# A change to a kernel

A Trainium2 kernel in Tile. Each change is traced through the code before it is run; then its result is given, and at the end why.

## The inputs

From the reference program:

~~~python
kernel_name = 'mk_gnn_resnorm_d4_gnn_r16_8f65f5'
~~~

The reference program's inputs, by name, type and shape:

~~~text
x: float32 [6250, 256]
src: int32 [106250]
dst: int32 [106250]
edge_type_16: int32 [106250]
edge_type_32: int32 [106250]
edge_weight1: float32 [106250, 1]
L0_gnn_W_l: float32 [256, 256]
L0_gnn_b_l: float32 [256]
L0_gnn_W_r: float32 [256, 256]
L0_gnn_gamma: float32 [256]
L0_gnn_beta: float32 [256]
L1_gnn_relvectors: float32 [16, 256]
L1_gnn_w_ih: float32 [768, 256]
L1_gnn_w_hh: float32 [768, 256]
L1_gnn_b_ih: float32 [768]
L1_gnn_b_hh: float32 [768]
L2_gnn_bases: float32 [8, 256, 256]
L2_gnn_w_comp: float32 [32, 8]
L3_gnn_W_qkv: float32 [256, 768]
L3_gnn_W_o: float32 [256, 256]
L3_gnn_ln1_g: float32 [256]
L3_gnn_ln1_b: float32 [256]
L3_gnn_W_i: float32 [256, 1024]
L3_gnn_W_out2: float32 [1024, 256]
L3_gnn_ln2_g: float32 [256]
L3_gnn_ln2_b: float32 [256]
~~~

## The kernel

This version passes the check below. Parts that the changes do not touch are left out, as marked.

~~~python
from contextlib import ExitStack
import numpy as np
import concourse.bass as bass
import concourse.tile as tile
from concourse import mybir
from concourse._compat import with_exitstack
F32 = mybir.dt.float32
F32R = mybir.dt.float32r
BF16 = mybir.dt.bfloat16
I32 = mybir.dt.int32
AF = mybir.ActivationFunctionType
ALU = mybir.AluOpType
# ... lines 13 to 18 stand in the diff
NP = N + 128
K = 15
LB = 48
STEP = 128 * K - LB
G = -(-E // STEP)
NSORT = 1 << 17
LASTK = -(-(E - STEP * (G - 1) + LB) // 128)
BIG = 1.0e30
CHECKED = "clamped or a node number"
def _kg(g):
    return K if g < G - 1 else LASTK
def _bc(ap, p=128):
    return bass.AP(tensor=ap.tensor, offset=ap.offset, ap=[[0, p]] + [list(s) for s in ap.ap[1:]])
class _Gnn:
    def __init__(self, ctx, tc, a):
        self.ctx, self.tc, self.nc, self.a = ctx, tc, tc.nc, a
    def setup(self):
        nc, a = self.nc, self.a
        cp = self.cp = self.ctx.enter_context(self.tc.tile_pool(name="const", bufs=1))
        dp = self.ctx.enter_context(self.tc.tile_pool(name="dram", bufs=1, space=DRAM))
        self.t1 = dp.tile([N + G * 128, 2 * D], F32, name="t1")
        self.t2 = dp.tile([NP, D], F32, name="t2")
        self.kv = dp.tile([NP, 2 * D], F32, name="kv")
        self.xq = dp.tile([NP, 4 * D], F32, name="xq")
# ... lines 43 to 45 left out
        xs = self.xstack = ExitStack()
        ep = self.ep = xs.enter_context(self.tc.tile_pool(name="early", bufs=1))
        src = self.src = ep.tile([128, G, K], I32, name="src")
        nc.sync.dma_start(src[:, 0:2], a["srcA"][:, 0:2])
        nc.sync.dma_start(src[:, 2:], a["srcA"][:, 2:])
        ngi = self.ngi = cp.tile([128, G + 1], I32, name="ngi")
        nc.scalar.dma_start(ngi, _bc(a["ng"]))
        rel = self.rel = ep.tile([128, G, K], F32, name="rel")
        iof = self.iof = cp.tile([128, 128], F32, name="iof")
        nc.gpsimd.iota(iof, pattern=[[1, 128]], base=0, channel_multiplier=0, allow_small_or_imprecise_dtypes=True)
# ... lines 56 to 58 left out
        nc.vector.tensor_tensor(self.ident, iof, iop, ALU.is_equal)
# ... lines 60 to 62 left out
        raw = cp.tile([128, G + 1], F32, name="raw")
        nc.vector.tensor_copy(raw, ngi)
        nc.vector.tensor_tensor_scan(ngf, raw, raw, 0.0, ALU.max, ALU.max)
        nc.vector.tensor_copy(ngi, ngf)
        cnt = self.cnt = cp.tile([128, G], F32, name="cnt")
        nc.vector.tensor_tensor(cnt, ngf[:, 1:], ngf[:, 0:G], ALU.subtract)
        self.msk = cp.tile([128, G], F32, name="msk")
        nc.vector.tensor_tensor(self.msk, iop[:, 0:G], cnt, ALU.is_lt)
        with self.tc.tile_pool(name="setup", bufs=1) as sp:
            dst = sp.tile([128, G, K], I32, name="dst")
            nc.scalar.dma_start(dst, a["dstA"])
            nc.vector.tensor_copy(rel, dst)
            nc.vector.tensor_tensor(rel, rel, ngf[:, 0:G, None].to_broadcast([128, G, K]), ALU.subtract)
        rows = self.rows = cp.tile([128, G], I32, name="rows")
        with self.tc.tile_pool(name="setup2", bufs=1) as sp:
            rf = sp.tile([128, G], F32, name="rf")
            df = sp.tile([128, G], F32, name="df")
            nc.gpsimd.iota(df, pattern=[[128, G]], base=N, channel_multiplier=1, allow_small_or_imprecise_dtypes=True)
            nc.vector.tensor_tensor(rf, ngf[:, 0:G], iop[:, 0:G], ALU.add)
            nc.vector.tensor_tensor(rf, rf, df, ALU.subtract)
# ... lines 83 to 97 stand in the diff
        r0 = g * n
        n = min(n, NP - r0)
        for t in (self.t1, self.t2, self.kv, self.xq):
            for c in range(0, t.shape[1], 2 * D):
                w = min(2 * D, t.shape[1] - c)
                nc.sync.dma_start(t[r0:r0 + n, c:c + w], self.z[0:n, 0:w])
        if g == 0:
            nc.sync.dma_start(self.a["out"][N:NP], self.z[:, 0:D])
    def node0(self, g):
        return self.nc.values_load(self.ngi[0:1, g:g + 1], engines=SP, min_val=0, max_val=N,
                                   skip_runtime_bounds_check_because=CHECKED)
    def gather(self, out, table, idx):
        return self.nc.gpsimd.indirect_dma_start(out=out, out_offset=None, in_=table,
                                                 in_offset=bass.IndirectOffsetOnAxis(ap=idx, axis=0))
# ... lines 112 to 131 left out
    def layer0(self, background):
# ... lines 133 to 135 left out
        with ExitStack() as ctx:
            pool = lambda n, b, **k: ctx.enter_context(tc.tile_pool(name=n, bufs=b, **k))
# ... lines 138 to 143 left out
            nc.scalar.dma_start(blb, _bc(a["bl"]))
# ... lines 145 to 150 left out
            outT = self.xg.rearrange("p g (h n) -> p g h n", h=2)
            sums = wp.tile([128, 2, G], F32, name="sums")
            c = 0
            for g in range(G):
                nr = self.node0(g)
                xt = wk.tile([128, 2, 128], F32, name="xt")
                nc.sync.dma_start(xt, a["xT"].rearrange("(h p) n -> p h n", p=128)[:, :, bass.ds(nr, 128)])
                pa = ps.tile([128, D + 1], F32, name="pa")
                for j in range(_kg(g)):
# ... lines 160 to 163 left out
                    nc.vector.tensor_scalar(S, self.iof, self.rel[:, g, j:j + 1], None, ALU.is_equal)
                    nc.tensor.matmul(pa, S, t, start=j == 0, stop=j == _kg(g) - 1)
# ... lines 166 to 174 left out
                nc.scalar.copy(mT, pt)
                po = ps.tile([128, D], F32, name="po")
                for h in range(2):
                    nc.tensor.matmul(po, xt[:, h], W[:, 2 + h], start=h == 0, stop=False)
                for h in range(2):
                    nc.tensor.matmul(po, mT[:, h], W[:, h], start=False, stop=h == 1)
                ob = wk.tile([128, D], F32, name="ob")
                nc.vector.tensor_tensor(ob, po, blb, ALU.add)
# ... lines 183 to 189 left out
                on = wk.tile([128, D], F32, name="on")
# ... lines 191 to 226 left out
            for q in range(G // B3):
                rT = wk.tile([128, 2, B3, 128], F32, name="rT", bufs=3)
# ... lines 229 to 231 left out
                ys = wk.tile([128, B3, D], F32, name="ys", bufs=3)
                mvs = sm.tile([128, B3, 2], F32, name="mvs")
                for i in range(B3):
                    g = q * B3 + i
                    nr = self.node0(g)
                    xr = wk.tile([128, D], F32, name="xr", bufs=8)
                    nc.sync.dma_start(xr, a["x"][bass.ds(nr, 128), :])
# ... lines 239 to 247 left out
                for i in range(B3):
                    g = q * B3 + i
                    xg = self.xg[:, g]
                    nc.vector.tensor_scalar(xg, ys[:, i], mvs[:, i, 0:1], mvs[:, i, 1:2], ALU.subtract, ALU.mult)
                    hl = wk.tile([128, 2, D], F32R, name="hl", bufs=6)
                    nc.scalar.copy(hl[:, 0], xg)
                    nc.vector.tensor_tensor(hl[:, 1], xg, hl[:, 0].bitcast(F32), ALU.subtract)
                    st = nc.gpsimd.indirect_dma_start(
                        out=self.t1, out_offset=bass.IndirectOffsetOnAxis(ap=self.rows[:, g:g + 1], axis=0),
# ... lines 257 to 260 left out
    def layer1(self):
        nc, tc, a = self.nc, self.tc, self.a
        with ExitStack() as ctx:
            pool = lambda n, b, **k: ctx.enter_context(tc.tile_pool(name=n, bufs=b, **k))
# ... lines 265 to 273 left out
            typ = wp.tile([128, G, K], I32, name="typ")
# ... lines 275 to 283 left out
            nc.scalar.copy(RW[0:16, 0:512], prw[0:16])
            nc.scalar.copy(RW[0:16, 512:768], prn[0:16, 0])
# ... lines 286 to 296 left out
            for g in range(G):
                nr = self.node0(g)
                kg = _kg(g)
                oh = wk.tile([128, K, 16], BF16, name="oh")
                nc.vector.tensor_tensor(oh, self.iof[:, None, 0:16].to_broadcast([128, K, 16]),
                                        typ[:, g, :, None].to_broadcast([128, K, 16]), ALU.is_equal)
                pa = ps.tile([128, D], F32, name="pa", bufs=2)
                pc = ps.tile([16, 128], F32, name="pc")
                for j in range(kg):
# ... lines 306 to 312 left out
                    nc.vector.tensor_scalar(S, self.iof, self.rel[:, g, j:j + 1], None, ALU.is_equal)
                    Sb = sp.tile([128, 128], BF16, name="Sb")
                    nc.vector.tensor_scalar(Sb, self.iof, self.rel[:, g, j:j + 1], None, ALU.is_equal)
                    for h in range(2):
                        nc.tensor.matmul(pa, S, t[:, h].bitcast(F32R), start=j == 0 and h == 0,
                                         stop=j == kg - 1 and h == 1)
                    nc.tensor.matmul(pc, oh[:, j], Sb, start=j == 0, stop=j == kg - 1)
                red = wk.tile([128, D], F32, name="red")
                nc.scalar.copy(red, pa)
                ct = cts[g % 2]
                nc.scalar.copy(ct[0:16], pc)
                h_ = self.xg[:, g]
# ... lines 325 to 330 left out
                nc.scalar.copy(T, pt)
# ... lines 332 to 351 left out
                nc.vector.tensor_tensor(y, h_, n_, ALU.subtract)
# ... lines 353 to 356 left out
                nc.vector.tensor_scalar(h_, y, mv[:, 0:1], mv[:, 1:2], ALU.subtract, ALU.mult)
                nc.sync.dma_start(self.t2[bass.ds(nr, 128), :], h_)
                self.pickers(g, ps, wk)
    def windows(self):
        nc = self.nc
        w = self.win = self.ep.tile([128, G, K], F32, name="win")
        self.wini = self.ep.tile([1, G, K], I32, name="wini")
        with self.tc.tile_pool(name="winp", bufs=1) as sp:
            wi = sp.tile([128, G, K], I32, name="wi")
            nc.scalar.dma_start(wi, _bc(self.a["first"]))
            nc.vector.tensor_copy(w, wi)
            nc.vector.tensor_tensor(w, w, self.ngf[:, 0:G, None].to_broadcast([128, G, K]), ALU.subtract)
            nc.vector.tensor_scalar(w, w, 0.0, 128.0, ALU.max, ALU.min)
            nc.vector.tensor_copy(self.wini, w[0:1])
            nc.vector.tensor_tensor(w, self.rel, w, ALU.subtract)
    def layer2(self):
        nc, tc, a = self.nc, self.tc, self.a
        self.windows()
        with ExitStack() as ctx:
            pool = lambda n, b, **k: ctx.enter_context(tc.tile_pool(name=n, bufs=b, **k))
# ... lines 377 to 384 stand in the diff
            nc.scalar.dma_start(wgt, a["wgtA"])
            wc = wp.tile([32, 8], F32, name="wc")
            nc.scalar.dma_start(wc, a["wcomp"])
            wc3 = wp.tile([32, 3, 8], BF16, name="wc3")
            for i in range(3):
                nc.vector.tensor_copy(wc3[:, i], wc)
                nc.vector.tensor_tensor(wc, wc, wc3[:, i], ALU.subtract)
            b2 = wp.tile([128, D], F32, name="b2")
# ... lines 393 to 463 stand in the diff
        with tc.tile_pool(name="sort", bufs=1) as sp, tc.tile_pool(name="sortp", bufs=2, space=PSUM) as pp:
            buf = [sp.tile([128, W], F32, name=f"sort{i}") for i in range(2)]
            ints = [b.bitcast(I32) for b in buf]
            nc.scalar.dma_start(ints[0], a["srcS"])
            nc.scalar.dma_start(ints[1], a["dstS"])
            nc.vector.tensor_scalar(ints[0], ints[0], 13, 0x40000000, ALU.logical_shift_left, ALU.bitwise_or)
            nc.vector.tensor_tensor(ints[0], ints[0], ints[1], ALU.bitwise_or)
            pi = sp.tile([128, 1], I32, name="pi")
            nc.gpsimd.iota(pi, pattern=[[0, 1]], base=0, channel_multiplier=1)
            bit = sp.tile([128, 7], I32, name="bit")
# ... lines 474 to 483 left out
            yield
# ... lines 485 to 491 left out
            def transpose():
                for q in range(W // 512):
# ... lines 494 to 496 left out
                    nc.scalar.copy(buf[1 - cur][:, q * 512:(q + 1) * 512], pt.rearrange("p a b -> p (a b)"))
            for k in range(1, 18):
# ... lines 499 to 510 left out
                yield
                m = k - 1
                if k > 10:
                    transpose()
                    cur = 1 - cur
                    yield
                    while m >= 7:
# ... lines 518 to 520 left out
                        yield
                    transpose()
                    cur = 1 - cur
                    yield
                while m >= 0:
# ... lines 526 to 528 left out
                    yield
            edge = sp.tile([1, LB], I32, name="edge")
# ... lines 531 to 533 left out
            yield from self.by_source(buf, pp)
            self.sorted = True
            while self.sorted:
                yield
    def by_source(self, buf, pp):
        nc, tc = self.nc, self.tc
        cp = self.cp
        idx = self.idx3 = cp.tile([128, G, K], I32, name="idx3")
        rel = self.rel3 = self.ep.tile([128, G, K], F32, name="rel3")
        n3i = self.n3i = cp.tile([1, G + 1], I32, name="n3i")
        step = self.step = cp.tile([128, G, K], F32, name="step")
        self.ends = cp.tile([128, G, 2, K], BF16, name="ends")
        keys = self.keys.bitcast(I32)
        at = lambda off, ap: bass.AP(tensor=keys.tensor, offset=keys.offset + off, ap=ap)
        with tc.tile_pool(name="bysrc", bufs=1) as sp:
            ef, f = (b[:, 0:G * K].rearrange("p (g j) -> p g j", g=G) for b in buf)
            ek, t = ef.bitcast(I32), f.bitcast(I32)
            nc.sync.dma_start(ek, at(0, [[K, 128], [STEP, G], [1, K]]))
            nk = sp.tile([128, G], I32, name="nk")
            nc.sync.dma_start(nk, at(LB, [[0, 128], [STEP, G]]))
            yield
# ... lines 555 to 558 left out
            yield
# ... lines 560 to 567 left out
            yield
            nc.vector.tensor_tensor(rel, ef, n3[:, 0:G, None].to_broadcast([128, G, K]), ALU.subtract)
            yield
# ... lines 571 to 573 left out
            yield
            for i, j in ((0, 0), (1, K - 1)):
                nc.vector.tensor_tensor(f, rel, rel[:, :, j:j + 1].to_broadcast([128, G, K]), ALU.not_equal)
                nc.vector.tensor_scalar(self.ends[:, :, i], f, -BIG, None, ALU.mult)
                yield
            ft = sp.tile([G, 2, 128], F32, name="ft")
            for i, j in ((0, 0), (1, K - 1)):
# ... lines 581 to 584 left out
                nc.scalar.copy(ft[:, i], pt)
# ... lines 586 to 598 left out
        yield
        self.check_sources()
    def pickers(self, g, ps, wk):
        nc = self.nc
        for q in range(4):
# ... lines 604 to 606 left out
            for i in range(n4):
                c = 4 * q + i
                nc.vector.tensor_scalar(st[:, 0, i], self.iof, self.rel3[:, g, c:c + 1], None, ALU.is_equal)
                nc.tensor.transpose(pS[:, i], st[:, 0, i], self.identb)
            nc.scalar.copy(st[:, 1, 0:n4], pS[:, 0:n4])
            nc.sync.dma_start(self.pick[g * 4 + q][:, :, 0:n4], st[:, :, 0:n4])
    def layer3(self):
# ... lines 614 to 617 left out
        with ExitStack() as ctx:
            pool = lambda n, b, **k: ctx.enter_context(tc.tile_pool(name=n, bufs=b, **k))
# ... lines 620 to 631 left out
            nc.scalar.dma_start(g2, _bc(a["ln2"][0:1]))
# ... lines 633 to 638 left out
            flat = lambda v: v.rearrange("p h j -> p (h j)")
            heads = lambda v: v.rearrange("p (h d) -> p h d", h=8)
            def row(g):
                return nc.values_load(self.n3i[0:1, g:g + 1], engines=SP, min_val=0, max_val=N,
                                      skip_runtime_bounds_check_because=CHECKED)
            def scores(g, o):
                Q = wk.tile([128, 2, D], F32, name="Q", bufs=3)
                nc.sync.dma_start(Q.rearrange("p h d -> p (h d)"), self.xq[bass.ds(row(g), 128), 2 * D:])
# ... lines 647 to 650 left out
                for q in range(NQ):
# ... lines 652 to 654 left out
                    for j in range(n4):
                        self.gather(t[:, j].rearrange("p h d -> p (h d)"), self.kv[0:N],
                                    self.idx3[:, g, 4 * q + j:4 * q + j + 1])
                    st = wk.tile([128, 4, 128], BF16, name="st", bufs=3)
                    nc.sync.dma_start(st[:, 0:n4], self.pick[g * 4 + q][:, 1, 0:n4])
                    ST = wk.tile([128, 4, 128], F32R, name="ST", bufs=3)
                    nc.scalar.copy(ST[:, 0:n4], st[:, 0:n4])
                    pr = wk.tile([128, 4, D], F32, name="pr")
                    for j2 in range(0, n4, 2):
                        n2 = min(2, n4 - j2)
                        pq = ps.tile([128, 2, D], F32, name="pq", bufs=3)
# ... lines 666 to 670 left out
                        yield
# ... lines 672 to 678 left out
                yield
            def attend(g, o, att):
# ... lines 681 to 716 left out
                late = []
                for q, t in enumerate(o["t"]):
# ... lines 719 to 732 left out
                    def add(q=q, vw=vw, n4=n4, S=S):
                        for j in range(n4):
                            c = 4 * q + j
                            nc.tensor.matmul(pa, S[:, j], vw[:, j], start=c == 0, stop=c == K - 1)
                    late = [add]
# ... lines 738 to 753 left out
            def nodes(q, att):
                y = nk.tile([128, B3, D], F32, name="y")
                mv = sm.tile([128, B3, 2], F32, name="mv")
                xs = nk.tile([128, B3, 2, D], F32, name="xs")
# ... lines 758 to 760 left out
                for i in range(B3):
# ... lines 762 to 767 left out
                    po = ps.tile([128, D], F32, name="po")
# ... lines 769 to 775 left out
                pre = nk.tile([128, 2, B3, 128], F32, name="pre")
# ... lines 777 to 786 left out
                for c in range(8):
                    pi = ps.tile([128, B3, 128], F32, name="pi")
                    for h in range(2):
                        nc.tensor.matmul(pi.rearrange("p i n -> p (i n)"), Wi[:, h, c * 128:(c + 1) * 128],
                                         pre[:, h].rearrange("p i n -> p (i n)"), start=h == 0, stop=h == 1)
                    nc.scalar.activation(u[:, c], pi, AF.Gelu)
                    yield
                y2 = nk.tile([128, B3, D], F32, name="y2")
                mv2 = sm.tile([128, B3, 2], F32, name="mv2")
                for i in range(B3):
                    po = ps.tile([128, D], F32, name="po")
                    for c in range(8):
                        nc.tensor.matmul(po, u[:, c, i], Wu[:, c], start=c == 0, stop=False)
                        if c % 4 == 3:
                            yield
                    for h in range(2):
                        nc.tensor.matmul(po[:, h * 128:(h + 1) * 128], pre[:, h, i], self.ident, start=False, stop=h == 1)
                    nc.scalar.copy(y2[:, i], po)
                    stats(y2[:, i], mv2[:, i])
                    yield
                root(mv2, 1e-12)
                mv3 = sm.tile([128, B3, 2], F32, name="mv3")
                for i in range(B3):
                    v = y2[:, i]
                    nc.vector.scalar_tensor_tensor(v, v, mv2[:, i, 0:1], g2, ALU.subtract, ALU.mult)
                    nc.vector.scalar_tensor_tensor(v, v, mv2[:, i, 1:2], xs[:, i, 1], ALU.mult, ALU.add)
                    stats(v, mv3[:, i])
                    yield
                root(mv3, 1e-5)
                for i in range(B3):
                    scale(y2[:, i], y2[:, i], mv3[:, i])
                    nc.sync.dma_start(a["out"][bass.ds(rows[i], 128), :], y2[:, i])
                    yield
            old, nodal = iter(()), iter(())
            att = None
            for g in range(G + B3 + 1):
                new = iter(())
                if g < G:
                    o = {}
                    new = scores(g, o)
                k = 0
                while True:
                    live = next(new, "end") != "end"
                    more = next(old, "end") != "end"
                    k += 1
                    for _ in range(1):
                        next(nodal, None)
                    if not live and not more:
                        break
                if g and g <= G and g % B3 == 0:
                    for _ in nodal:
                        pass
                    nodal = nodes(g // B3 - 1, att)
                if g < G:
                    if g % B3 == 0:
                        att = nk.tile([128, B3, D], F32, name="att", bufs=2)
                    old = attend(g, o, att[:, g % B3])
                else:
                    old = iter(())
            for _ in nodal:
                pass
    def note(self, col, v, op=ALU.max):
        self.nc.vector.tensor_reduce(self.bad[0:v.shape[0], col:col + 1], v, AX.XY if len(v.shape) == 3 else AX.X, ALU.max)
    def check_destinations(self):
        nc, tc = self.nc, self.tc
        W = NSORT // 128
        with tc.tile_pool(name="chk", bufs=1) as sp:
            d = sp.tile([128, W + 1], I32, name="d")
# ... lines 855 to 862 left out
            nc.vector.tensor_scalar(l, self.rel[0:1, :, 0], 0.0, None, ALU.is_equal)
            self.note(2, l)
            v = sp.tile([128, G, K], F32, name="v")
            nc.vector.tensor_tensor(v, self.rel, self.cnt[:, :, None].to_broadcast([128, G, K]), ALU.is_lt)
            w = sp.tile([128, G, K], F32, name="w")
            nc.vector.tensor_scalar(w, self.win, 15.5, None, ALU.is_gt)
            nc.vector.tensor_tensor(v, v, w, ALU.mult)
            self.note(3, v)
    def check_sources(self):
        nc, tc = self.nc, self.tc
        with tc.tile_pool(name="chk3", bufs=1) as sp:
            c = sp.tile([128, G], F32, name="c")
            nc.vector.tensor_tensor(c, self.n3[:, 1:], self.n3[:, 0:G], ALU.subtract)
# ... lines 876 to 878 left out
            nc.vector.tensor_scalar(l, self.rel3[0:1, :, 0], 0.0, None, ALU.is_equal)
            self.note(5, l)
    def verdict(self):
        nc, tc = self.nc, self.tc
        with tc.tile_pool(name="ver", bufs=1) as sp, tc.tile_pool(name="verp", bufs=1, space=PSUM) as pp:
# ... lines 884 to 891 left out
            self.verdict_i = self.cp.tile([1, 1], I32, name="verdict")
            nc.vector.tensor_copy(self.verdict_i, one)
        return nc.values_load(self.verdict_i, min_val=0, max_val=1 << 20, skip_runtime_bounds_check_because="a count")
    def general(self):
        nc, tc, a = self.nc, self.tc, self.a
        EC = -(-E // 128) * 128
        NB = -(-N // 128) * 128
# ... lines 899 to 901 left out
        with ExitStack() as ctx:
            pool = lambda n, b, **k: ctx.enter_context(tc.tile_pool(name=n, bufs=b, **k))
# ... lines 904 to 907 left out
            xs = [dp.tile([NB, D], F32, name=f"gx{i}") for i in range(3)]
# ... lines 909 to 911 left out
            nc.vector.tensor_tensor(idb, self.iof, self.iop, ALU.is_lt)
# ... lines 913 to 916 left out
            def fill(acc, v):
# ... lines 918 to 920 left out
                with tc.For_i(0, TR, 128) as i:
                    nc.sync.dma_start(acc[bass.ds(i, 128), :], z)
            def chunk(i, key):
                e = wk.tile([128, 4], I32, name="e")
                nc.sync.dma_start(e, a["edges"][bass.ds(i, 128), :])
# ... lines 926 to 928 left out
                nc.vector.tensor_copy(kb, kf.to_broadcast([128, 128]))
                pt = ps.tile([128, 128], F32, name="pt")
                nc.tensor.transpose(pt, kb, self.ident)
                M = wk.tile([128, 128], F32, name="M")
                nc.vector.tensor_scalar(M, pt, kf, None, ALU.is_equal)
# ... lines 934 to 937 left out
                nc.vector.tensor_tensor(r[:, 1:2], r[:, 1:2], kf, ALU.subtract)
                nc.vector.tensor_tensor(r[:, 1:2], r[:, 1:2], r[:, 0:1], ALU.mult)
                nc.vector.tensor_tensor(r[:, 1:2], r[:, 1:2], kf, ALU.add)
                row = wk.tile([128, 1], I32, name="row")
                nc.vector.tensor_copy(row, r[:, 1:2])
                return e, M, row
# ... lines 944 to 947 left out
            def combine(acc, row, M, v, op=ALU.add):
                w = v.shape[1]
                t = fetch(f"r{w}", acc, row, w)
                for c in range(0, w, D):
                    n = w if w < 2 * D else D
                    if c and n == w:
                        break
                    pv = ps.tile([128, n], F32, name="pv")
                    nc.tensor.matmul(pv, M, v[:, c:c + n], start=True, stop=True)
                    nc.vector.tensor_tensor(t[:, c:c + n], t[:, c:c + n], pv, ALU.add)
                put(acc, row, t)
            def put(acc, row, t):
                nc.gpsimd.indirect_dma_start(out=acc, out_offset=bass.IndirectOffsetOnAxis(ap=row, axis=0),
# ... lines 961 to 965 left out
            def rows(name, table, i, n, w):
                t = wk.tile([128, w], F32, name=name)
                nc.sync.dma_start(t[0:n], table[bass.ds(i, n), :])
# ... lines 969 to 980 left out
            def norm(y, n, eps):
                mv = self.norm_stats(wk, y[0:n], eps)
                nc.vector.tensor_scalar(y[0:n], y[0:n], mv[:, 0:1], mv[:, 1:2], ALU.subtract, ALU.mult)
# ... lines 984 to 986 left out
            with tc.For_i(0, EC, 128) as i:
                e, M, row = chunk(i, 1)
# ... lines 989 to 991 left out
                combine(accs[D + 1], row, M, v)
            Wl, Wr = load("gWl", w2(a["WlT"]), [128, 2, D]), load("gWr", w2(a["WrT"]), [128, 2, D])
            bl = load("gbl", _bc(a["bl"]), [128, D])
            gam, bet = load("ggam", _bc(a["bn"][0:1]), [128, D]), load("gbet", _bc(a["bn"][1:2]), [128, D])
            tot = wp.tile([128, 2, D], F32, name="gtot")
            nc.vector.memset(tot, 0.0)
            def sage(i, n):
# ... lines 999 to 1002 left out
                nc.vector.reciprocal(d[0:n], d[0:n])
                nc.vector.tensor_scalar(g[0:n, 0:D], g[0:n, 0:D], d[0:n], None, ALU.mult)
                gT, xT = turned("gT", g[:, 0:D], n), turned("xT", x, n)
                po = ps.tile([128, D], F32, name="po")
                product(po, list(zip(two(gT), two(Wl))) + list(zip(two(xT), two(Wr))), n)
                o = wk.tile([128, D], F32, name="o")
                nc.vector.tensor_tensor(o[0:n], po[0:n], bl[0:n], ALU.add)
# ... lines 1010 to 1017 stand in the diff
                nc.sync.dma_start(mid[bass.ds(i, n), :], o[0:n])
            blocks(sage)
            onem = wp.tile([128, 128], F32, name="onem")
            nc.vector.memset(onem, 1.0)
            mean = wp.tile([128, 2, D], F32, name="gmean")
            def total(j):
                po = ps.tile([128, D], F32, name="po")
                nc.tensor.matmul(po, onem, tot[:, j], start=True, stop=True)
                nc.vector.tensor_scalar(mean[:, j], po, 1.0 / N, None, ALU.mult)
            total(0)
            def spread(i, n):
                o = rows("o", mid, i, n, D)
                nc.vector.tensor_tensor(o[0:n], o[0:n], mean[0:n, 0], ALU.subtract)
# ... lines 1031 to 1036 left out
            def first(i, n):
                o = rows("o", mid, i, n, D)
                x = rows("x", a["x"], i, n, D)
                nc.vector.tensor_tensor(o[0:n], o[0:n], mean[0:n, 0], ALU.subtract)
# ... lines 1041 to 1046 left out
                nc.sync.dma_start(xs[0][bass.ds(i, n), :], o[0:n])
            blocks(first)
            fill(accs[D], 0.0)
            with tc.For_i(0, EC, 128) as i:
                e, M, row = chunk(i, 1)
                v = fetch("x", xs[0][0:N], self.capped(wk, e, 0), D)
                r = fetch("o", a["rel"], e[:, 2:3], D)
                nc.vector.tensor_tensor(v, v, r, ALU.add)
                combine(accs[D], row, M, v)
            Wih, Whh = load("gWih", w2(a["WihT"]), [128, 2, 3 * D]), load("gWhh", w2(a["WhhT"]), [128, 2, 3 * D])
            bih, bhh = load("gbih", _bc(a["bih"]), [128, 3 * D]), load("gbhh", _bc(a["bhh"]), [128, 3 * D])
            def gru(i, n):
                h = rows("x", xs[0], i, n, D)
# ... lines 1060 to 1063 left out
                for out, l, W, b in ((gi, rT, Wih, bih), (gh, hT, Whh, bhh)):
                    for c in range(3):
                        po = ps.tile([128, D], F32, name="po")
                        product(po, [(l[:, k], W[:, k, c * D:(c + 1) * D]) for k in range(2)], n)
                        nc.vector.tensor_tensor(out[0:n, c * D:(c + 1) * D], po[0:n], b[0:n, c * D:(c + 1) * D], ALU.add)
# ... lines 1069 to 1076 left out
                nc.vector.tensor_tensor(y[0:n], h[0:n], m, ALU.subtract)
# ... lines 1078 to 1081 left out
                nc.sync.dma_start(xs[1][bass.ds(i, n), :], y[0:n])
            blocks(gru)
            fill(accs[8 * D], 0.0)
            with tc.For_i(0, EC, 128) as i:
                e, M, row = chunk(i, 1)
                x = fetch("x", xs[1][0:N], self.capped(wk, e, 0), D)
# ... lines 1088 to 1093 left out
                combine(accs[8 * D], row, M, v)
            bas = load("gbas", a["bases"].rearrange("b (h p) o -> p b h o", p=128), [128, 8, 2, D])
            Wq = load("gWqkv", w2(a["Wqkv"]), [128, 2, 3 * D])
            def rgcn(i, n):
                z = rows("r2048", accs[8 * D], i, n, 8 * D)
                x = rows("x", xs[1], i, n, D)
                zT = turned("zT", z, n)
                po = ps.tile([128, D], F32, name="po")
                product(po, [(zT[:, 2 * b + h], bas[:, b, h]) for b in range(8) for h in range(2)], n)
                y = wk.tile([128, D], F32, name="y")
                nc.vector.scalar_tensor_tensor(y[0:n], po[0:n], 0.0, x[0:n], ALU.max, ALU.add)
                norm(y, n, 1e-5)
                nc.sync.dma_start(xs[2][bass.ds(i, n), :], y[0:n])
                yT = turned("xT", y, n)
                qkv = wk.tile([128, 3 * D], F32, name="gi")
                for c in range(3):
                    pc = ps.tile([128, D], F32, name="po")
                    product(pc, [(yT[:, k], Wq[:, k, c * D:(c + 1) * D]) for k in range(2)], n)
                    nc.vector.tensor_copy(qkv[0:n, c * D:(c + 1) * D], pc[0:n])
                nc.sync.dma_start(gk[bass.ds(i, n), :], qkv[0:n])
# ... lines 1114 to 1116 left out
            with tc.For_i(0, EC, 128) as i:
                e, M, row = chunk(i, 0)
# ... lines 1119 to 1123 left out
                nc.sync.dma_start(sc[bass.ds(i, 128), :], s)
                nc.vector.tensor_scalar(M, M, BIG, -BIG, ALU.mult, ALU.add)
                t = fetch("c8", accs[8], row, 8)
                m = wk.tile([128, 8], F32, name="m8")
                for h in range(8):
                    b = wk.tile([128, 128], F32, name="kb")
                    nc.vector.tensor_copy(b, s[:, h:h + 1].to_broadcast([128, 128]))
# ... lines 1131 to 1135 left out
                put(accs[8], row, t)
            fill(accs[D + 8], 0.0)
            with tc.For_i(0, EC, 128) as i:
                e, M, row = chunk(i, 0)
# ... lines 1140 to 1142 left out
                nc.vector.tensor_tensor(s, s, m, ALU.subtract)
                v = wk.tile([128, D + 8], F32, name="v264")
                nc.scalar.activation(v[:, D:], s, AF.Exp, scale=1.0 / 32.0 ** 0.5)
                nc.vector.tensor_tensor(heads(v[:, 0:D]), heads(k[:, 2 * D:]), v[:, D:, None].to_broadcast([128, 8, 32]), ALU.mult)
                combine(accs[D + 8], row, M, v)
            Wo, Wi = load("gWo", w2(a["Wo"]), [128, 2, D]), load("gWi", w2(a["Wi"]), [128, 2, 1024])
            Wu = load("gWu", w2(a["Wu"]), [128, 8, D])
            lns = [load(f"gln{i}", _bc(r), [128, D]) for i, r in enumerate(
                (a["lnr"][0:1], a["lnr"][1:2], a["ln2"][0:1], a["ln2"][1:2]))]
            def last(i, n):
                g = rows("g264", accs[D + 8], i, n, D + 8)
                x = rows("x", xs[2], i, n, D)
# ... lines 1155 to 1158 left out
                nc.vector.tensor_tensor(heads(o)[0:n], heads(g[:, 0:D])[0:n], d[0:n, :, None].to_broadcast([n, 8, 32]), ALU.mult)
                oT = turned("gT", o, n)
                po = ps.tile([128, D], F32, name="po")
                product(po, list(zip(two(oT), two(Wo))), n)
                p = wk.tile([128, D], F32, name="sq")
                nc.vector.tensor_tensor(p[0:n], po[0:n], x[0:n], ALU.add)
# ... lines 1165 to 1169 left out
                for c in range(4):
                    pi = ps.tile([128, D], F32, name="po")
# ... lines 1172 to 1174 left out
                po = ps.tile([128, D], F32, name="po")
                product(po, list(zip(two(uT), two(Wu))), n)
                y = wk.tile([128, D], F32, name="y")
                nc.vector.tensor_tensor(y[0:n], po[0:n], p[0:n], ALU.add)
# ... lines 1179 to 1183 left out
                nc.sync.dma_start(a["out"][bass.ds(i, n), :], y[0:n])
            blocks(last)
    def capped(self, pool, e, col):
# ... lines 1187 to 1190 left out
        i = pool.tile([128, 1], I32, name=f"capi{col}")
        nc.vector.tensor_copy(i, f)
        return i
@with_exitstack
def tile_gnn(ctx: ExitStack, tc: tile.TileContext, a: dict, stop=9):
    k = _Gnn(ctx, tc, a)
    k.setup()
    sort = k.sort()
    def background(n):
        for _ in range(n):
            next(sort, None)
# ... lines 1202 to 1207 stand in the diff
    k.sorted = False
# ... lines 1209 to 1220 stand in the diff
def _layout(x, src, dst, edge_type_16, edge_type_32, edge_weight1, **w):
    src, dst = np.asarray(src), np.asarray(dst)
    pick = STEP * np.arange(G)[:, None] + np.arange(128 * K)[None]
    def slots(v, lo, hi):
        v = np.asarray(v).reshape(-1)
        v = np.concatenate([np.full(LB, lo, v.dtype), v, np.full(STEP * G + 128 * K - E, hi, v.dtype)])
        return v[pick].reshape(G, K, 128)
    lanes = lambda s: np.ascontiguousarray(s.transpose(2, 0, 1))
# ... lines 1229 to 1250 left out
    o["edges"] = np.ascontiguousarray(np.stack([tail(src, N), tail(dst, N), tail(edge_type_16, 0), tail(edge_type_32, 0)], 1))
# ... lines 1252 to 1256 left out
    o["typB"] = np.ascontiguousarray(slots(edge_type_32, 0, 0).reshape(G, K * 128))
    o["wgtA"] = lanes(slots(edge_weight1, 0, 0))
    o["wcomp"] = g("L2_gnn_w_comp")
    o["bases"] = g("L2_gnn_bases")
# ... lines 1261 to 1281 left out
~~~

## The check

Each version is built for the chip and then run in the instruction-level simulator with its race detector on. The run must end, and the outputs must be finite and agree with the reference within bounds. A version can fail by a data race, a semaphore race, a deadlock, NaN or inf, wrong values, a read of memory that it has not written, or a refusal by the build. The simulator fills memory that was never written with NaN and refuses most reads of bytes that still belong to an earlier tile. Tile gives a tile its slot at its first write; tiles of one tag take their slots in the order in which the code first writes them, while other ready work may be reordered; a deadlock over slots is found when the kernel is built. The race detector takes semaphore waits and drains, with what follows from them, as order. Queue order serves between TensorE's matmuls and transposes, except in the row-tile case below; on another engine it does not order a compute instruction's write after an earlier compute instruction's read, whatever the distance. It also counts as data races, when nothing orders them, two engines on one PSUM bank and 32-partition quadrant, reads included; two matmuls from different row tiles of one tiling mode into one bank and quadrant; and two Pool instructions in which different Q7 cores both read or both write the same 16 partitions, the cores being counted from each operand's start partition. A wait on an engine's compute instruction covers its earlier compute instructions. Most reads of SBUF or PSUM bytes last written under another tensor's name are refused, padding included.

## Change 1, to the kernel above

~~~diff
--- before.py
+++ after.py
@@ -13,6 +13,7 @@
 AX = mybir.AxisListType
 SP = (mybir.EngineType.SP,)
 DVE = (mybir.EngineType.DVE,)
+ORDERED = {mybir.EngineType.PE, mybir.EngineType.DVE, mybir.EngineType.Activation}
 PSUM = bass.MemoryType.PSUM
 DRAM = bass.MemoryType.DRAM
 N, D, E = 6250, 256, 106250
@@ -83,15 +84,18 @@
             nc.vector.tensor_tensor(rf, rf, self.msk, ALU.mult)
             nc.vector.tensor_tensor(rf, rf, df, ALU.add)
             nc.vector.tensor_copy(rows, rf)
-        self.xg = ep.tile([128, G, D], F32, name="xg")
+        xs = self.gstack = ExitStack()
+        self.xg = xs.enter_context(self.tc.tile_pool(name="xg", bufs=1)).tile([128, G, D], F32, name="xg")
         self.z = cp.tile([128, 2 * D], F32, name="z")
         nc.vector.memset(self.z, 0.0)
         self.bad = cp.tile([128, 8], F32, name="bad")
         nc.vector.memset(self.bad, 0.0)
         self.ones = cp.tile([128, 1], F32, name="ones")
         nc.vector.memset(self.ones, 1.0)
+    def release_early(self):
+        self.xstack.close()
     def release_xg(self):
-        self.xstack.close()
+        self.gstack.close()
     def clear(self, g):
         nc = self.nc
         n = NP // G + 1
@@ -377,8 +381,12 @@
             wp, wk, sm = pool("l2w", 1), pool("l2k", 2), pool("l2m", 4)
             gp = pool("l2g", 16)
             ps = pool("l2p", 1, space=PSUM)
-            bases = wp.tile([128, 8, 2, D], F32, name="bases")
-            nc.scalar.dma_start(bases, a["bases"].rearrange("b (h p) o -> p b h o", p=128))
+            bases = wp.tile([128, 2, 8, 2, D], F32R, name="bases")
+            with tc.tile_pool(name="l2r", bufs=1) as rp:
+                raw = rp.tile([128, 8, 2, D], F32, name="raw")
+                nc.scalar.dma_start(raw, a["bases"].rearrange("b (h p) o -> p b h o", p=128))
+                nc.scalar.copy(bases[:, 0], raw)
+                nc.vector.tensor_tensor(bases[:, 1], raw, bases[:, 0].bitcast(F32), ALU.subtract)
             Wqkv = wp.tile([128, 2, 3 * D], F32, name="Wqkv")
             nc.scalar.dma_start(Wqkv, a["Wqkv"].rearrange("(h p) o -> p h o", p=128))
             wgt = wp.tile([128, G, K], F32, name="wgt")
@@ -393,71 +401,127 @@
             nc.scalar.dma_start(b2, _bc(a["ln2"][1:2]))
             zero = wp.tile([128, 1], F32, name="zero")
             nc.vector.memset(zero, 0.0)
-            NZ = 2 * 8 * 144
-            for g in range(G):
-                nr = self.node0(g)
+            ctx.enter_context(tc.manual_schedule(engines=ORDERED))
+            flat = lambda v: v.rearrange("p h b n -> p (h b n)")
+            def coefficients(g, o):
                 kg = _kg(g)
-                _, ws = nc.values_load_multi_w_load_instructions(
+                t32 = wk.tile([32, K * 128], I32, name="t32")
+                nc.sync.dma_start(t32, _bc(a["typB"][g:g + 1], 32))
+                _, o["ws"] = nc.values_load_multi_w_load_instructions(
                     self.wini[0:1, g, 0:kg], engines=DVE, min_val=0, max_val=128,
                     skip_runtime_bounds_check_because=CHECKED)
-                t32 = wk.tile([32, K * 128], I32, name="t32")
-                nc.sync.dma_start(t32, _bc(a["typB"][g:g + 1], 32))
-                oT = wk.tile([32, K * 128], BF16, name="oT")
+                yield
+                z = o["z"] = wk.tile([128, 2, 8, 144], F32, name="z")
+                for h in range(2):
+                    nc.scalar.copy(flat(z[:, h:h + 1]), zero.to_broadcast([128, 8 * 144]))
+                    yield
+                oT = wk.tile([32, K * 128], BF16, name="oT", bufs=1)
                 nc.vector.tensor_scalar(oT, t32, self.iop[0:32, 0:1], None, ALU.is_equal)
+                yield
                 pcf = ps.tile([128, K, 3, 8], F32, name="pcf")
                 for j in range(kg):
                     nc.tensor.matmul(pcf[:, j], oT[:, j * 128:(j + 1) * 128], wc3.rearrange("p c b -> p (c b)"),
                                      start=True, stop=True)
+                o16 = wk.tile([128, K, 16], F32, name="o16")
+                nc.vector.tensor_tensor(o16, self.iof[:, None, 0:16].to_broadcast([128, K, 16]),
+                                        self.win[:, g, :, None].to_broadcast([128, K, 16]), ALU.is_equal)
+                yield
                 cf = wk.tile([128, K, 8], F32, name="cf")
                 nc.vector.tensor_reduce(cf[:, 0:kg], pcf[:, 0:kg].rearrange("p j c b -> p j b c"), AX.X, ALU.add)
                 nc.vector.tensor_tensor(cf[:, 0:kg], cf[:, 0:kg],
                                         wgt[:, g, 0:kg, None].to_broadcast([128, kg, 8]), ALU.mult)
-                o16 = wk.tile([128, K, 16], F32, name="o16")
-                nc.vector.tensor_tensor(o16, self.iof[:, None, 0:16].to_broadcast([128, K, 16]),
-                                        self.win[:, g, :, None].to_broadcast([128, K, 16]), ALU.is_equal)
-                S8 = wk.tile([128, K, 8, 16], F32, name="S8")
-                nc.vector.tensor_tensor(S8[:, 0:kg], o16[:, 0:kg, None, :].to_broadcast([128, kg, 8, 16]),
-                                        cf[:, 0:kg, :, None].to_broadcast([128, kg, 8, 16]), ALU.mult)
-                z = wk.tile([128, 2, 8, 144], F32, name="z")
-                nc.scalar.copy(z.rearrange("p h b n -> p (h b n)"), zero.to_broadcast([128, NZ]))
-                for j in range(kg):
+                yield
+                S8 = o["S8"] = wk.tile([128, K, 8, 16], F32, name="S8")
+                for j in range(0, kg, 5):
+                    n = min(5, kg - j)
+                    nc.vector.tensor_tensor(S8[:, j:j + n], o16[:, j:j + n, None, :].to_broadcast([128, n, 8, 16]),
+                                            cf[:, j:j + n, :, None].to_broadcast([128, n, 8, 16]), ALU.mult)
+                    yield
+            def edges(g, o):
+                z, late = o["z"], []
+                for j in range(_kg(g)):
                     t = gp.tile([128, D], F32, name="t")
                     self.gather(t, self.t2[0:N], self.src[:, g, j:j + 1])
-                    pz = ps.tile([128, 2, 8, 16], F32, name="pz", bufs=3)
+                    pz = ps.tile([128, 2, 8, 16], F32, name="pz", bufs=4)
                     for h in range(2):
                         nc.tensor.matmul(pz[:, h], t[:, h * 128:(h + 1) * 128],
-                                         S8[:, j].rearrange("p b n -> p (b n)"), start=True, stop=True)
-                    zw = z[:, :, :, bass.ds(ws[j], 16)]
-                    nc.vector.tensor_tensor(zw, zw, pz, ALU.add)
+                                         o["S8"][:, j].rearrange("p b n -> p (b n)"), start=True, stop=True)
+                    for f in late:
+                        f()
+                    def add(j=j, pz=pz):
+                        zw = z[:, :, :, bass.ds(o["ws"][j], 16)]
+                        nc.vector.tensor_tensor(zw, zw, pz, ALU.add)
+                    late = [add]
+                    yield
+                late[0]()
+            def combine(g, o):
+                z = o["z"]
+                o["row"] = self.node0(g)
+                o["x"] = wk.tile([128, D], F32, name="x")
+                nc.sync.dma_start(o["x"], self.t2[bass.ds(o["row"], 128), :])
+                zs = wk.tile([128, 2, 2, 8, 128], F32R, name="zs", bufs=1)
                 po = ps.tile([128, D], F32, name="po")
-                for b in range(8):
-                    for h in range(2):
-                        nc.tensor.matmul(po, z[:, h, b, 0:128], bases[:, b, h], start=b + h == 0, stop=b + h == 8)
-                xg = self.xg[:, g]
+                for h in range(2):
+                    nc.scalar.copy(zs[:, 0, h], z[:, h, :, 0:128])
+                    for b in (0, 4):
+                        nc.vector.tensor_tensor(zs[:, 1, h, b:b + 4], z[:, h, b:b + 4, 0:128],
+                                                zs[:, 0, h, b:b + 4].bitcast(F32), ALU.subtract)
+                        yield
+                c = 0
+                for h in range(2):
+                    for b in range(8):
+                        for i, j in ((0, 0), (0, 1), (1, 0)):
+                            nc.tensor.matmul(po, zs[:, i, h, b], bases[:, j, b, h], start=c == 0, stop=c == 47)
+                            c += 1
+                            if c % 5 == 0:
+                                yield
+                o["po"] = po
+            def tables(g, o):
+                nr = o["row"]
                 y = wk.tile([128, D], F32, name="y")
-                nc.vector.scalar_tensor_tensor(y, po, 0.0, xg, ALU.max, ALU.add)
+                nc.vector.scalar_tensor_tensor(y, o["po"], 0.0, o["x"], ALU.max, ALU.add)
                 mv = self.norm_stats(sm, y, 1e-5)
                 xq = wk.tile([128, 4, D], F32, name="xq")
                 nc.vector.tensor_scalar(xq[:, 0], y, mv[:, 0:1], mv[:, 1:2], ALU.subtract, ALU.mult)
+                yield
                 pt = ps.tile([128, 2, 128], F32, name="pt")
                 for h in range(2):
                     nc.tensor.transpose(pt[:, h], xq[:, 0, h * 128:(h + 1) * 128], self.ident)
                 T = wk.tile([128, 2, 128], F32, name="T")
                 nc.scalar.copy(T, pt)
+                yield
+                nc.vector.tensor_tensor(xq[:, 1], xq[:, 0], b2, ALU.add)
                 pk = ps.tile([128, 2 * D], F32, name="pk")
                 for h in range(2):
                     nc.tensor.matmul(pk, T[:, h], Wqkv[:, h, D:], start=h == 0, stop=h == 1)
+                    yield
                 pq = ps.tile([128, D], F32, name="pt")
                 for h in range(2):
                     nc.tensor.matmul(pq, T[:, h], Wqkv[:, h, 0:D], start=h == 0, stop=h == 1)
                 kv = wk.tile([128, 2 * D], F32, name="kv")
                 nc.scalar.copy(kv, pk)
-                nc.vector.tensor_tensor(xq[:, 1], xq[:, 0], b2, ALU.add)
+                nc.sync.dma_start(self.kv[bass.ds(nr, 128), :], kv)
+                yield
                 qh = xq[:, 2:4].bitcast(F32R)
                 nc.scalar.copy(qh[:, 0], pq)
                 nc.vector.tensor_tensor(qh[:, 1], pq, xq[:, 2], ALU.subtract)
-                nc.sync.dma_start(self.kv[bass.ds(nr, 128), :], kv)
                 nc.sync.dma_start(self.xq[bass.ds(nr, 128), :], xq.rearrange("p h d -> p (h d)"))
+                yield
+            os = [{} for _ in range(G + 1)]
+            for _ in coefficients(0, os[0]):
+                pass
+            tab = iter(())
+            for g in range(G + 1):
+                new = edges(g, os[g]) if g < G else iter(())
+                com = combine(g - 1, os[g - 1]) if g else iter(())
+                pre = coefficients(g + 1, os[g + 1]) if g + 1 < G else iter(())
+                while True:
+                    live = [next(i, "end") != "end" for i in (new, com, tab, pre)]
+                    if not any(live):
+                        break
+                tab = tables(g - 1, os[g - 1]) if g else iter(())
+            for _ in tab:
+                pass
     def sort(self):
         nc, tc, a = self.nc, self.tc, self.a
         W = NSORT // 128
@@ -1010,8 +1074,8 @@
                 s = wk.tile([128, D], F32, name="sq")
                 nc.vector.tensor_tensor(s[0:n], o[0:n], o[0:n], ALU.mult)
                 nc.vector.tensor_reduce(d[0:n], s[0:n], AX.X, ALU.add)
+                nc.vector.tensor_scalar(d[0:n], d[0:n], 1e-24, None, ALU.max)
                 nc.scalar.activation(d[0:n], d[0:n], AF.Sqrt)
-                nc.vector.tensor_scalar(d[0:n], d[0:n], 1e-12, None, ALU.max)
                 nc.vector.reciprocal(d[0:n], d[0:n])
                 nc.vector.tensor_scalar(o[0:n], o[0:n], d[0:n], None, ALU.mult)
                 nc.vector.tensor_tensor(tot[0:n, 0], tot[0:n, 0], o[0:n], ALU.add)
@@ -1202,6 +1266,8 @@
     background(1)
     k.layer0(lambda: background(4))
     if stop == 0:
+        k.release_xg()
+        k.release_early()
         return tc.nc.sync.dma_start(a["out"][0:N], k.t1[0:N, 0:D])
     while not k.sorted:
         background(1)
@@ -1209,12 +1275,16 @@
     background(1)
     k.layer1()
     if stop == 1:
+        k.release_xg()
+        k.release_early()
         return tc.nc.sync.dma_start(a["out"][0:N], k.t2[0:N])
+    k.release_xg()
     k.layer2()
     if stop == 2:
+        k.release_early()
         return tc.nc.sync.dma_start(a["out"][0:N], k.xq[0:N, 0:D])
     k.check_destinations()
-    k.release_xg()
+    k.release_early()
     k.layer3()
     with tc.If(k.verdict() > 0):
         k.general()
~~~

### Trace

1. The hunks, in order.
   - Header: adds `ORDERED`, naming PE, DVE and Activation.
   - Setup: `xg` moves from pool `early` to its own pool `xg` on `gstack`; `release_early` closes `xstack`, `release_xg` closes `gstack`.
   - Layer 2 weights: `bases` becomes `[128, 2, 8, 2, D]` F32R, split from `raw` in a short pool `l2r`.
   - Layer 2 body: `tc.manual_schedule(engines=ORDERED)` is entered, and the loop becomes generators `coefficients`, `edges`, `combine`, `tables`. Tags in `l2k` (bufs 2): `t32`, `z`, `o16`, `cf`, `S8`, `x`, `y`, `xq`, `T`, `kv`; `oT` and `zs` have bufs 1. PSUM: `pcf`, `pz` (bufs 4), `po`, `pt`, `pk`.
   - `general`: the clamp moves before the square root, to 1e-24.
   - Driver: releases move; `release_xg` now precedes `layer2`.

2. Constants. STEP = 128*15 - 48 = 1872. G = ceil(106250/1872) = 57. LASTK = ceil((106250 - 1872*56 + 48)/128) = ceil(1466/128) = 12. So kg is 15 for g = 0..55 and 12 for g = 56.

3. Pool release. Is `xg` read after `release_xg`? The old layer 2 read `xg = self.xg[:, g]`; the new one reads `o["x"]`, loaded from `self.t2[bass.ds(o["row"], 128), :]`. Layer 1 wrote the same values with `nc.sync.dma_start(self.t2[bass.ds(nr, 128), :], h_)`. Rows past a group's count may belong to the next group, but they exist in `t2`, and `clear` zeroes the tail. `src`, `rel`, `win` and `rel3` stay in `early`, still open through `check_destinations`. The pool nesting is last-in first-out: `gstack` closes before `xstack`. Closed.

4. Space. Freed: 57*256*4 = 58368 bytes per partition. Added: `bases` 16384, `zs` 16384, `x` 2048, `raw` 16384 for a while, less 3840 for `oT`. That is 47360, below what was freed. PSUM banks: `pcf` 15*24*4 = 1440 bytes, one bank; `pz` four; `po`, `pt`, `pk` one each (`pk` is 2048 bytes). The total is 8 of 8, which just fits provided no other PSUM pool is open; the sort pools end when `k.sorted = False` lets the generator finish before `layer1`.

5. Operands. `bases[:, 0]` is written by ScalarE and `bases[:, 1]` by VectorE, both into F32R; `zs` likewise. The matmul takes `zs[:, i, h, b]` `[128,128]` and `bases[:, j, b, h]` `[128,256]`, both F32R. The product count is 2*8*3 = 48, so `start=c == 0` and `stop=c == 47` bracket one group in one bank. Dropping the low-by-low product loses only a tiny term. No value fault here.

6. `pz` under a fixed order. In trip j, PE issues the two matmuls of `pz_j`, then DVE adds `pz_{j-1}`; the last add is `late[0]()`. Two tiles are live at a time against four slots. `ws` for g and g+1 are both live, up to 30 DVE values; the Trainium skill does not say how many registers an engine has.

7. `z` under a fixed order. Could a slot be awaited by an instruction that stands before the slot's last reader on the same engine? `z = o["z"] = wk.tile([128, 2, 8, 144], F32, name="z")` has no `bufs`, and `wk` is `pool("l2k", 2)`, so there are two slots. Before the loop, `coefficients(0)` runs out: z(0) takes slot 0. In trip g = 0, `pre` is `coefficients(1)`: z(1) takes slot 1; `edges(0)` adds into z(0). No `combine` runs there.

8. Trip g = 1: `new` = edges(1), `com` = combine(0), `tab` empty (tables(0) is not set up until this trip's end, tables(g-1) being empty at g = 0), `pre` = coefficients(2). Each round calls them in that order.
   - Round 1: `com` issues on Activation `nc.scalar.copy(zs[:, 0, 0], z[:, 0, :, 0:128])` from z(0), on DVE the part b = 0, and yields. `pre` issues the `t32` load and the `ws` loads and yields.
   - Round 2: `com` resumes in `for b in (0, 4)`, issues DVE b = 4 for h = 0 and yields. `pre` allocates z(2) and issues on Activation `nc.scalar.copy(flat(z[:, 0:1]), zero...)`, its first write.
   - Round 3: `com` takes h = 1 and issues on Activation `nc.scalar.copy(zs[:, 0, 1], z[:, 1, :, 0:128])`, again reading z(0).
   - Round 4: `com` issues DVE b = 4 for h = 1, the last read of z(0).

9. The slot for z(2). It needs z(0) or z(1) released. z(1) is being filled by `edges(1)` through this trip and is read by `combine(1)` in trip 2, so it is later still. z(0) is released only after the Activation copy of round 3 and the DVE subtracts of rounds 3 and 4. Activation is in `ORDERED`, so the round 2 write of z(2) stands ahead of the round 3 copy. The write waits for the slot, the slot waits for the copy, and the copy waits behind the write. That is a closed cycle on one engine.

10. Can something break the cycle? Without the fixed order the scheduler could move the copy of z(0) h = 1 ahead, since it depends only on z(0)'s adds, all issued in trip 0. `ctx.enter_context(tc.manual_schedule(engines=ORDERED))` is entered before any generator runs and names Activation, so the written order holds there, as the name and argument state. A difference in yields does not save it: the yield is indented inside the b loop, giving four yields before the matmuls, against one yield before `z` in `coefficients`. No data-dependent branch is involved; it happens at g = 1 on every schedule.

11. Other tags, for the same question. `zs` (1 buffer): the matmuls of `combine(g-1)` all stand in trip g, before the next trip's copies. `po`: tables reads it in round 1 of the next trip, ahead of `combine`'s matmuls in round 5. `S8`: readers of group g-1 ended in trip g-1. `x`: two live at most. `pt`/`pq` share one slot, with copy T between them. These are free of cycles.

12. `general`: max(sum, 1e-24) then Sqrt gives at least about 1e-12, equivalent to the old clamp.

13. Weighing. Space, legality and values close as far as printed lines show; register pressure is an unproved build risk. The `z` cycle of steps 8 and 9 is certain at the first trip that uses a third `z`, and a slot deadlock is found when the kernel is built, before any simulation. The forecast is a deadlock over the two `z` slots on Activation.

Verdict before the run: it deadlocks (chance of passing: 6 in 100).

### Result

The version deadlocked.

~~~text
DeadlockException: Deadlock detected!
Tile x_25215 (needed by I-25216, InstDMACopy from kernel.py::461) is waiting for a slot of tag 'x' (without tag= or offset=, a tile's tag is its name) of pool 'l2k' (bufs=2); all of that tag's slots are held by x_24699, x_24943.
Tile t32_25231 (needed by I-25232, InstDMACopy from kernel.py::409) is waiting for a slot of tag 't32' (without tag= or offset=, a tile's tag is its name) of pool 'l2k' (bufs=2); all of that tag's slots are held by t32_24705, t32_24959.
Tile z_24747 (needed by I-24748, InstTensorCopy from kernel.py::416) is waiting for a slot of tag 'z' (without tag= or offset=, a tile's tag is its name) of pool 'l2k' (bufs=2); all of that tag's slots are held by z_24476, z_24554.
Tile t_25090 (needed by I-25093, InstDMACopy from kernel.py::114) is waiting for a slot of tag 't' (without tag= or offset=, a tile's tag is its name) of pool 'l2g' (bufs=16); all of that tag's slots are held by t_24802, t_24818, t_24833, t_24847, t_24861, t_24874, t_24887, t_24900, t_24913, t_24924, t_24933, t_24992, t_25008, t_25022, t_25034, t_25071.
If the tiles on a line above must be live at the same time, raise bufs= for their tag or give some of them another tag.
  line 1348, in kernel: with tile.TileContext(nc) as tc:
~~~

## Trying a fix

Steps 8 to 10 found it: `z_24747`, first written by I-24748, is z(2), and `z_24476` and `z_24554` are z(0) and z(1). The `x`, `t32` and `t` lines follow from that stall. The zeroing must come after `combine`'s fourth round; moving it needs no third slot.

~~~diff
--- before.py
+++ after.py
@@ -412,8 +412,4 @@
                     skip_runtime_bounds_check_because=CHECKED)
                 yield
-                z = o["z"] = wk.tile([128, 2, 8, 144], F32, name="z")
-                for h in range(2):
-                    nc.scalar.copy(flat(z[:, h:h + 1]), zero.to_broadcast([128, 8 * 144]))
-                    yield
                 oT = wk.tile([32, K * 128], BF16, name="oT", bufs=1)
                 nc.vector.tensor_scalar(oT, t32, self.iop[0:32, 0:1], None, ALU.is_equal)
@@ -432,4 +428,8 @@
                                         wgt[:, g, 0:kg, None].to_broadcast([128, kg, 8]), ALU.mult)
                 yield
+                z = o["z"] = wk.tile([128, 2, 8, 144], F32, name="z")
+                for h in range(2):
+                    nc.scalar.copy(flat(z[:, h:h + 1]), zero.to_broadcast([128, 8 * 144]))
+                    yield
                 S8 = o["S8"] = wk.tile([128, K, 8, 16], F32, name="S8")
                 for j in range(0, kg, 5):
~~~

The zeroing now starts in round 5 of `coefficients`, after the last reads of the older `z` in round 4 of `combine`. Every slot is then awaited only by instructions written after its last readers, and `z` is complete before the next trip's `edges`. Slot counts and bytes stay the same. The earlier `oT` and `pcf` keep free slots. What remains is a fault the deadlock hid: up to 30 live offsets on DVE, or a race; those weigh moderately. Chance of passing: 85 in 100.

The patched version passed the check.

The run confirms that moving the zeroing removes the deadlock and that nothing it hid fails the check; it was not run on a chip. The patch cures the fault and keeps the whole change. It gives up only the early fill: the zeroing of `z` starts in round 5 instead of round 2, `oT`, `pcf`, `o16` and `cf` are written two rounds earlier, and `S8` still starts in round 7. "must come after `combine`'s fourth round" is too strict: round 3 would already serve, since `com` is called before `pre` and issues its last Activation read of the older `z` there, and the DVE reads of rounds 3 and 4 wait for nothing that Activation issues after the zeroing.

## Why change 1 failed

On an engine held to the written order, the first write of a tile must stand after that engine's last reads of the tile whose slot it takes. The rule comes from the message and the printed order. In the old kernel no `manual_schedule` stood over these lines, and all reads of `z` preceded the next group's fill.

On a chip. The build stops while the instructions are being ordered, so no program exists and nothing reaches a chip.

The trace in hindsight. The forecast was right, and steps 8 and 9 decided it. Step 10 rested partly on what `manual_schedule(engines=ORDERED)` does, read from its name; the message bears that out. Step 3's remark on the tail rested on left-out calls of `clear`. Step 6's doubt over 30 DVE values is settled: the patched version loads the same `ws` in the same round and passes. The tags that step 11 cleared needed no repair in it, and it moves only the lines that create and zero `z`.

To carry over. When interleaved generators are put under a fixed engine order, count the rounds to a tile's first write and to the last read of the tile whose slot it takes: on one engine the write must come later, and also after whatever that engine issues for the other engines' last reads to wait on.
